# A change to a kernel

A Trainium2 kernel in Tile. Each change is traced through the code before it is run; then its result is given, and at the end why.

## The inputs

From the reference program:

~~~python
kernel_name = 'mk_seq_preln_d1_jaxref_r4_56402a'
_drawn_inputs = setup_inputs
def setup_inputs(seed: int=0):
    np.random.seed(seed)
    _w = jnp.asarray
    def _L0_attn_setup():
        import jax, jax.numpy as jnp
        import numpy as np
        EMBED_DIM = 512
        NUM_HEADS = 32
        HEAD_DIM = EMBED_DIM // NUM_HEADS
        BATCH = 2
        SEQ_LEN = 512
        key = jax.random.key(seed)
        ks = jax.random.split(key, 5)
        scale = 1.0 / np.sqrt(EMBED_DIM)
        x = jax.random.normal(ks[0], (BATCH, SEQ_LEN, EMBED_DIM), dtype=jnp.float32)
        Wq = jax.random.normal(ks[1], (EMBED_DIM, EMBED_DIM), dtype=jnp.float32) * scale
        Wk = jax.random.normal(ks[2], (EMBED_DIM, EMBED_DIM), dtype=jnp.float32) * scale
        Wv = jax.random.normal(ks[3], (EMBED_DIM, EMBED_DIM), dtype=jnp.float32) * scale
        Wo = jax.random.normal(ks[4], (EMBED_DIM, EMBED_DIM), dtype=jnp.float32) * scale
        return {'x': x, 'Wq': Wq, 'Wk': Wk, 'Wv': Wv, 'Wo': Wo}
    _L0_attn_in = _L0_attn_setup()
    def _L0_ffn_setup():
        import jax, jax.numpy as jnp
        import numpy as np
        HIDDEN = 512
        INTER = 1376
        LUT_SIZE = 16
        def _ghost_linear(x, idx, lut):
            w = lut[idx]
            return jnp.einsum('bsh,oh->bso', x, w)
        key = jax.random.key(seed)
        k_x, k_lut, k_g, k_u, k_d = jax.random.split(key, 5)
        x = jax.random.normal(k_x, (2, 1024, HIDDEN), dtype=jnp.float32)
        lut = jax.random.normal(k_lut, (LUT_SIZE,), dtype=jnp.float32) * 0.02
        gate_idx = jax.random.randint(k_g, (INTER, HIDDEN), 0, LUT_SIZE, dtype=jnp.int32)
        up_idx = jax.random.randint(k_u, (INTER, HIDDEN), 0, LUT_SIZE, dtype=jnp.int32)
        down_idx = jax.random.randint(k_d, (HIDDEN, INTER), 0, LUT_SIZE, dtype=jnp.int32)
        return {'x': x, 'lut': lut, 'gate_idx': gate_idx, 'up_idx': up_idx, 'down_idx': down_idx}
    _L0_ffn_in = _L0_ffn_setup()
    _d = {'L0_attn_x': _L0_attn_in['x'], 'L0_attn_Wq': _L0_attn_in['Wq'], 'L0_attn_Wk': _L0_attn_in['Wk'], 'L0_attn_Wv': _L0_attn_in['Wv'], 'L0_attn_Wo': _L0_attn_in['Wo'], 'L0_ffn_lut': _L0_ffn_in['lut'], 'L0_ffn_gate_idx': _L0_ffn_in['gate_idx'], 'L0_ffn_up_idx': _L0_ffn_in['up_idx'], 'L0_ffn_down_idx': _L0_ffn_in['down_idx']}
    _x0 = _d['L0_attn_x']
    _d['L0_attn_x'] = jax.random.normal(jax.random.fold_in(jax.random.key(seed), 1), (2, 2048, 512), dtype=_x0.dtype)
    del _x0
    return _d
def setup_inputs(seed=0):
    import zlib
    import numpy as np
    out = dict(_drawn_inputs(seed))
    spreads = {}
    factors = {}
    for name, (base, spread) in spreads.items():
        noise = np.random.default_rng([zlib.crc32(name.encode()), seed]).standard_normal(out[name].shape)
        drawn = base * np.exp(spread * noise) if base else spread * noise
        out[name] = jnp.asarray(drawn.astype(out[name].dtype))
    for name, factor in factors.items():
        out[name] = (out[name] * factor).astype(out[name].dtype)
    return out
~~~

## The kernel

This version passes the check below. Parts that the changes do not touch are left out, as marked.

~~~python
from contextlib import ExitStack
import concourse.bass as bass
import concourse.tile as tile
from concourse import mybir
from concourse._compat import with_exitstack
from concourse.masks import make_identity
F32 = mybir.dt.float32
BF16 = mybir.dt.bfloat16
I32 = mybir.dt.int32
I16 = mybir.dt.int16
AF = mybir.ActivationFunctionType
ALU = mybir.AluOpType
AX = mybir.AxisListType
ENG = mybir.EngineType
PSUM = bass.MemoryType.PSUM
DRAM = bass.MemoryType.DRAM
P = 128
H = 256
EPS = 1e-5
QK_SCALE = 0.25
@with_exitstack
def tile_attn_ffn(
# ... lines 23 to 34 left out
):
    nc = tc.nc
    B, S, E = x.shape
    KB = E // P
    NLUT = lut.shape[1]
    INTER = down_idx.shape[0]
    J = 4
    CH = J * P
    NCH = B * S // CH
    CPB = S // CH
    NBLK = NCH * J
    NPR = NCH // 2
    FT = [(f, min(P, INTER - f)) for f in range(0, INTER, P)]
    NFT = len(FT)
    NPAIR = NFT // 2
    assert E == 512 and NLUT == 16 and S % CH == 0 and NFT == 2 * NPAIR + 1
    assert B == 2 and NCH == 8
    Q = 32
# ... lines 53 to 56 left out
    )
    const = ctx.enter_context(tc.tile_pool(name="const", bufs=1))
    small = ctx.enter_context(tc.tile_pool(name="small", bufs=3))
    wdp = ctx.enter_context(tc.tile_pool(name="wdp", bufs=1))
    dram = ctx.enter_context(tc.tile_pool(name="dram", bufs=1, space=DRAM))
    ident = const.tile([P, P], F32, tag="ident", name="ident")
    lut_sb = const.tile([P, NLUT], F32, tag="lut", name="lut_sb")
    lut_x = const.tile([P, NLUT // 2], I32, tag="lutx", name="lut_x")
    eps_sb = const.tile([P, 1], F32, tag="eps", name="eps_sb")
    lut_i = lut_sb.bitcast(I32)
    wd = wdp.tile([P, NFT, E], F32, tag="wd", name="wd")
    nd = dram.tile([NCH, P, KB, J, P], F32, tag="nd", name="nd")
    xnd = dram.tile([NCH, P, KB, J, P], F32, tag="xnd", name="xnd")
    hd = dram.tile([NCH, NFT, P, CH], F32, tag="hd", name="hd")
    keep = tc.alloc_tile_pool(name="keep", bufs=1)
    def room(tag, name):
        return keep.tile([P, J, E], F32, tag=tag, name=name)
    wgu = tc.alloc_tile_pool(name="wgu", bufs=1)
    sums = tc.alloc_tile_pool(name="sums", bufs=10)
    gub = tc.alloc_tile_pool(name="gub", bufs=1, side="right")
    xnp = tc.alloc_tile_pool(name="xnp", bufs=1, side="right")
    def sub(dest, a, b):
        nc.vector.tensor_tensor(dest, a, b, ALU.subtract)
    def add(dest, a, b):
        nc.vector.tensor_tensor(dest, a, b, ALU.add)
    class Norm:
        def __init__(self, c, name, back=None):
            self.name, self.back = f"{name}{c}", back
            if back:
                self.std, self.mean = back.rstd, back.nmr
            self.rstd = const.tile([P, J], F32, tag=f"rstd_{self.name}", name=f"rstd_{self.name}")
            self.nmr = const.tile([P, J], F32, tag=f"nmr_{self.name}", name=f"nmr_{self.name}")
            self.minus, self.scale = -1.0, 1.0
        def stats(self, j, block):
            if j == 0:
                self.mv = small.tile([P, J, 2], F32, tag="mv", name=f"mv_{self.name}")
                self.r0 = small.tile([P, J], F32, tag="r0", name=f"r0_{self.name}")
                self.q = small.tile([P, J], F32, tag="q", name=f"q_{self.name}")
            st = small.tile([P, 6], F32, tag="st", name=f"st_{self.name}_{j}")
            nc.vector.bn_stats(st, block)
            nc.vector.bn_aggr(self.mv[:, j, :], st)
        def sums(self, j, total, block):
            if j == 0:
                self.mv = small.tile([P, J, 2], F32, tag="mv", name=f"mv_{self.name}")
                self.r0 = small.tile([P, J], F32, tag="r0", name=f"r0_{self.name}")
                self.q = small.tile([P, J], F32, tag="q", name=f"q_{self.name}")
            mean, var = self.mv[:, j, 0:1], self.mv[:, j, 1:2]
            junk = xnp.tile([P, E], BF16, tag="junk", name=f"junk_{self.name}_{j}", bufs=1)
            nc.scalar.mul(mean, total, -1.0 / E)
            nc.scalar.activation(junk, block, AF.Square, bias=mean, accum_out=var)
            self.minus, self.scale = 1.0, 1.0 / E
        def sqrt(self, a, b):
            nc.scalar.activation(self.r0[:, a:b], self.mv[:, a:b, 1], AF.Sqrt, bias=eps_sb, scale=self.scale)
        def first(self, block):
            self.xn = xnp.tile([P, KB, 2, P], F32, tag="xn", name=f"xn_{self.name}_0", bufs=2)
            x = block.rearrange("p (i e) -> p i e", i=KB)
            half = KB // 2
            self.rest(0, 1, lambda: nc.vector.tensor_scalar(
                self.xn[:, half:, 0, :], x[:, half:, :], self.mv[:, 0, 0:1], self.rstd[:, 0:1],
                ALU.subtract, ALU.mult,
            ))
            nc.scalar.activation(
                self.xn[:, :half, 0, :], x[:, :half, :], AF.Identity,
                bias=self.nmr[:, 0:1], scale=self.rstd[:, 0:1],
            )
        def rest(self, a, b, between=lambda: None):
            r0, q = self.r0[:, a:b], self.q[:, a:b]
            mean, var = self.mv[:, a:b, 0], self.mv[:, a:b, 1]
            rstd, nmr = self.rstd[:, a:b], self.nmr[:, a:b]
            stt = nc.vector.scalar_tensor_tensor
            nc.vector.reciprocal(r0, r0)
            if self.scale != 1.0:
                nc.vector.tensor_scalar_mul(var, var, self.scale)
            stt(q, var, EPS, r0, ALU.add, ALU.mult)
            stt(q, q, -0.5, r0, ALU.mult, ALU.mult)
            stt(rstd, q, 1.5, r0, ALU.add, ALU.mult)
            between()
            stt(nmr, mean, self.minus, rstd, ALU.mult, ALU.mult)
            if self.back:
                nc.vector.reciprocal(self.std[:, a:b], rstd)
                nc.vector.tensor_scalar_mul(self.mean[:, a:b], mean, -self.minus)
        def pair(self, j, block, quarters=False):
            if j % 2 == 0:
                self.xn = xnp.tile([P, KB, 2, P], F32, tag="xn", name=f"xn_{self.name}_{j}", bufs=2)
            to = self.xn[:, :, j % 2, :]
            if quarters:
                to = to.rearrange("p i (m a) -> p m i a", a=Q)
                block = block.rearrange("p (m i a) -> p m i a", i=KB, a=Q)
            else:
                block = block.rearrange("p (i e) -> p i e", i=KB)
            self.normed(j, block, to)
            return self.xn
        def store(self, j, dest):
            if j % 2:
                nc.scalar.dma_start(dest[:, :, j - 1 : j + 1, :], self.xn)
        def undone(self, j, xn, to):
            nc.scalar.activation(
                to.rearrange("p (m i a) -> p i m a", i=KB, a=Q),
                xn.rearrange("p i (m a) -> p i m a", a=Q), AF.Identity,
                bias=self.mean[:, j : j + 1], scale=self.std[:, j : j + 1],
            )
        def normed(self, j, block, to):
            nc.scalar.activation(
                to, block, AF.Identity, bias=self.nmr[:, j : j + 1],
                scale=self.rstd[:, j : j + 1],
            )
    class Job:
        def __init__(self, name, rows, cols, load, dest, after, gate):
            self.name, self.rows, self.cols = name, rows, cols
            self.load, self.dest, self.after, self.gate = load, dest, after, gate
        def fetch(self, queue=nc.gpsimd):
            self.idx = gub.tile([P, 512], I32, tag="idx", name=f"idx_{self.name}", bufs=2)[
                : self.rows, : self.cols
            ]
            self.load(queue, self.idx)
        def cast(self):
            self.b3 = self.bits("b3", 2)
            nc.scalar.copy(self.b3, self.idx)
        def bits(self, tag, bufs):
            t = gub.tile([P, 512], I16, tag=tag, name=f"{tag}_{self.name}", bufs=bufs)
            return t[: self.rows, : self.cols]
        def ops(self):
            rows, f, idx, b3 = self.rows, self.cols / 1024, self.idx, self.b3
            vec = nc.vector
            w = self.dest()
            b1, b2 = self.bits("b1", 1), self.bits("b2", 1)
            vec.tensor_scalar(b1, b3, 2, None, ALU.bitwise_and)
            vec.tensor_scalar(b2, b3, 4, None, ALU.bitwise_and)
            yield 0.2 + 0.54 * f
            vec.tensor_scalar(idx, idx, 31, 31, ALU.logical_shift_left, ALU.arith_shift_right)
            yield 0.1 + 0.55 * f
            vec.tensor_scalar(b3, b3, 8, None, ALU.bitwise_and)
            yield 0.1 + 0.27 * f
            masks = [None, b1, b2, b3]
            def pick(level, at, dest):
                if level == 1:
                    k = at // 2
                    vec.tensor_scalar(
                        dest.bitcast(I32), idx, lut_x[:rows, k : k + 1],
                        lut_i[:rows, at : at + 1], ALU.bitwise_and, ALU.bitwise_xor,
                    )
                    yield 0.2 + 0.55 * f
                    return
                yield from pick(level - 1, at, dest)
                half = 1 << (level - 1)
                t = gub.tile(
                    [P, 512], F32, tag="pick", name=f"{self.name}_{level}_{at}", bufs=3
                )[:rows, : self.cols]
                yield from pick(level - 1, at + half, t)
                vec.copy_predicated(dest, masks[level - 1], t)
                yield 0.1 + 1.17 * f
            yield from pick(4, 0, w)
            yield from self.after()
    gw, gu = {}, {}
    l2a, l2b = {}, {}
    passed = [0]
    def gate_job(f):
        f0, rows = FT[f]
        n = KB * rows
        def load(queue, idx):
            queue.dma_start(idx, gate_idx[:, KB * f0 : KB * f0 + n])
        def dest():
            t = wgu.tile([P, KB, P], F32, tag="wg", name=f"wg_{f}", bufs=3)
            gw[f] = t.rearrange("p k r -> p (k r)")[:, :n]
            return gw[f]
        def after():
            gw[f] = gw[f].rearrange("p (k r) -> p k r", k=KB)
            if f % 2 and f > 1:
                t = wgu.tile([P, 4, P], F32, tag="l", name=f"l_{f}", bufs=1)
                a11, a12 = gw[f - 1][:, 2, :], gw[f - 1][:, 3, :]
                a21, a22 = gw[f][:, 2, :], gw[f][:, 3, :]
                s1, s2, s3, s4 = (t[:, q, :] for q in range(4))
                for op, d, u, v in (
                    (add, s1, a21, a22), (sub, s2, s1, a11), (sub, s3, a11, a21), (sub, s4, a12, s2)
                ):
                    op(d, u, v)
                    yield 0.25
                l2a[f // 2] = {"22": a22, "S1": s1, "S2": s2, "S3": s3, "S4": s4}
        return Job(f"g{f}", P, n, load, dest, after, lambda: f < 3 + passed[0])
    def up_job(f):
        f0, rows = FT[f]
        n = KB * rows
        up = []
        def load(queue, idx):
            queue.dma_start(idx, up_idx[:, KB * f0 : KB * f0 + n])
        def dest():
            t = wgu.tile([P, KB, P], F32, tag="wu", name=f"wu_{f}", bufs=2)
            up.append(t.rearrange("p k r -> p (k r)")[:, :n])
            return up[0]
        def after():
            g, u = gw[f], up[0].rearrange("p (k r) -> p k r", k=KB)
            t = wgu.tile([P, 3, 2, P], F32, tag="s", name=f"s_{f}", bufs=2)
            a11, a12, a21, a22 = g[:, 0:2, :], g[:, 2:4, :], u[:, 0:2, :], u[:, 2:4, :]
            s1, s2, s4 = (t[:, q, :, :rows] for q in range(3))
            for op, d, v, w in (
                (add, s1, a21, a22), (sub, s2, s1, a11), (sub, a21, a11, a21), (sub, s4, a12, s2)
            ):
                op(d, v, w)
                yield 0.42
            gu[f] = {"11": a11, "12": a12, "S3": a21, "22": a22, "S1": s1, "S2": s2, "S4": s4}
            if f == NFT - 1:
                t = wgu.tile([P, 4, P], F32, tag="l", name=f"l_{f}", bufs=1)
                both, minus = t[:, 0, :rows], t[:, 1, :rows]
                add(both, a12[:, 0, :], a12[:, 1, :])
                nc.vector.tensor_scalar_mul(minus, a12[:, 0, :], -1.0)
                yield 0.42
                gu[f]["both"], gu[f]["minus"] = both, minus
        return Job(f"u{f}", P, n, load, dest, after, lambda: f < 2 + passed[0])
    def down_job(i):
        f0, rows = FT[i]
        return Job(
            f"wd{i}", rows, E, lambda queue, idx: queue.dma_start(idx, down_idx[f0 : f0 + rows, :]),
            lambda: wd[:rows, i, :], lambda: iter(()), lambda: True,
        )
    jobs = [job(f) for f in range(2) for job in (gate_job, up_job)]
    jobs += [down_job(i) for i in range(6)]
    for f in range(2, NFT - 1, 2):
        jobs += [gate_job(f), up_job(f), gate_job(f + 1), up_job(f + 1), down_job(5 + f // 2)]
    jobs += [gate_job(NFT - 1), up_job(NFT - 1), down_job(NFT - 1)]
    assert len(jobs) == 3 * NFT
    def looked_up():
        for i, job in enumerate(jobs):
            while not job.gate():
                yield None
            if i == 0:
                job.cast()
            for k, cost in enumerate(job.ops()):
                yield cost
                if k == 9 and i + 1 < len(jobs):
                    jobs[i + 1].cast()
            if i + 2 < len(jobs):
                jobs[i + 2].fetch()
    lookup = looked_up()
    owed = [0.0]
    def pump(us):
        owed[0] = min(owed[0] + us, 2 * us + 1.0)
        while owed[0] > 0:
            cost = next(lookup, None)
            if cost is None:
                return
            owed[0] -= cost
# ... lines 298 to 300 left out
    nc.sync.dma_start(xc[1], xr[1])
    nc.sync.dma_start(lut_sb, lut.to_broadcast([P, NLUT]))
    for c in range(2, 4):
        nc.sync.dma_start(xc[c], xr[c])
    jobs[0].fetch(nc.sync)
    for c in range(4, NCH):
        nc.sync.dma_start(xc[c], xr[c])
    jobs[1].fetch(nc.sync)
    def load_weight(src, tag, name):
        t = room(tag, name)
        nc.sync.dma_start(t, src.rearrange("(k p) f -> p k f", p=P))
        return t
    nc.gpsimd.memset(eps_sb, EPS)
    make_identity(nc, ident)
    nc.scalar.activation(small.tile([P, 1], F32, tag="warm", name="warm"), eps_sb, AF.Sqrt)
    pps = tc.alloc_tile_pool(name="pps", bufs=1, space=PSUM)
    def bank(name):
        return pps.tile([P, E], F32, tag="ps", name=name, bufs=8)
    idle = bank("idle")
    for i in range(3):
        nc.tensor.matmul(
            idle.rearrange("p (k r) -> p k r", k=KB), ident,
            ident.unsqueeze(1).to_broadcast([P, KB, P]), start=True, stop=True,
        )
    ln1 = [Norm(c, "a") for c in range(NCH)]
    ln2 = [Norm(c, "f", back=ln1[c]) for c in range(NCH)]
    gp = {}
    STORED = 3
# ... lines 329 to 341 left out
    class Operand(dict):
        def __init__(self, name, todo):
            self.name, self.todo = name, [lambda op=op: op() for op in todo]
        def new(self, tag):
            self[tag] = sums.tile([P, 2, H], F32, tag="e", name=f"{tag}_{self.name}")
            return self[tag]
    def left(t, name, order=("S2", "S4", "S1")):
        a11, a21 = t[:, 0:2, :H], t[:, 0:2, H:]
        a12, a22 = t[:, 2:4, :H], t[:, 2:4, H:]
        def s3():
            for tag in order:
                o.new(tag)
            sub(a21, a11, a21)
            o.update({"11": a11, "12": a12, "22": a22, "S3": a21})
# ... lines 356 to 363 left out
        def t3():
            for tag in order:
                o.new(tag)
            sub(b12, b22, b12)
            o.update({"11": b11, "21": b21, "22": b22, "T3": b12})
# ... lines 369 to 374 left out
    def gram_out(b):
        gs[b] = room(f"sq{b}", f"g_{b}")
        for i in range(KB):
            nc.scalar.copy(gs[b][:, i, i * P :], gp[b][i][:, i * P :])
    def gram_mirror(b):
        g, copies = gs[b], []
        for m in range(1, KB):
            ps = bank(f"gt_{b}_{m}")
            for i in range(m):
                nc.tensor.transpose(
                    ps[:, i * P : (i + 1) * P], g[:, i, m * P : (m + 1) * P], ident
                )
            copies.append(lambda d=g[:, m, : m * P], u=ps[:, : m * P]: nc.scalar.copy(d, u))
        return copies
    def stats1(c, *js):
        for j in js:
            ln1[c].stats(j, xc[c][:, j, :])
# ... lines 392 to 405 left out
    def second(a):
        stats1(1, a, a + 1)
        ln1[1].sqrt(a, a + 2)
        ln1[1].rest(a, a + 2)
    second(0)
    lut_pairs = lut_i.rearrange("p (k two) -> p k two", two=2)
    ahead = []
    to_store = [divmod(k, J) for k in range(STORED * J)]
    def n_stored():
        c, j = to_store.pop(0)
        t = sums.tile([P, E], F32, tag="e", name=f"n_{c}_{j}")
        ln1[c].normed(j, xc[c][:, j, :], t)
        nc.scalar.dma_start(nd[c][:, :, j, :], t.rearrange("p (i e) -> p i e", i=KB))
    for c in range(1, NCH):
        for j in range(J):
# ... lines 421 to 433 left out
            elif ahead and c > STORED + 2:
                for op in ahead[:4]:
                    op()
                del ahead[:4]
            else:
                pump(1.9)
            if c == 1 and j == 1:
                nc.vector.tensor_tensor(
                    lut_x, lut_pairs[:, :, 0], lut_pairs[:, :, 1], ALU.bitwise_xor
                )
            if c == CPB and j == 1:
                gram_out(0)
            if c == CPB + 1 and j == 3:
                wk_sb = load_weight(wk, "a0", "wk_sb")
                wq_sb = load_weight(wq, "a1", "wq_sb")
                wk_ops = right(wk_sb, "wk")
                ahead += wk_ops.todo
            if c == CPB and j == 3:
                copies = gram_mirror(0)
            if c == CPB + 1 and j == 1:
                for copy in copies:
                    copy()
                g_ops = [left(gs[0], "g_0")]
                ahead += g_ops[0].todo
    class Square:
        def __init__(self, a, b, dest, name):
            self.a, self.b, self.name = a, b, name
            self.c11, self.c12 = dest[:, 0:2, :H], dest[:, 0:2, H:]
            self.c21, self.c22 = dest[:, 2:4, :H], dest[:, 2:4, H:]
        def mm(self, ps, a, b, first):
            for m in range(2):
                for k in range(2):
                    nc.tensor.matmul(
                        ps[:, m, :], self.a[a][:, k, m * P : (m + 1) * P], self.b[b][:, k, :],
                        start=first and m == k == 0, stop=k == 1,
                        skip_group_check=not (first and m == 0),
                    )
        def view(self, tag):
            return bank(f"{tag}_{self.name}").rearrange("p (m h) -> p m h", m=2)
        def a1(self):
            self.u = self.view("ea")
            self.mm(self.u, "11", "11", True)
            nc.scalar.copy(self.c11, self.u)
        def c1(self):
            self.v = self.view("ec")
            self.mm(self.v, "S3", "T3", True)
            nc.scalar.copy(self.c22, self.v)
        def a2(self):
            self.mm(self.u, "S2", "T2", False)
            nc.scalar.copy(self.c21, self.u)
        def b1(self):
            w = self.view("eb")
            self.mm(w, "12", "21", True)
            add(self.c11, w, self.c11)
        def c2(self):
            self.mm(self.v, "22", "T4", False)
            add(self.c21, self.v, self.c21)
        def a3(self):
            self.mm(self.u, "S1", "T1", False)
            add(self.c22, self.u, self.c22)
        def a4(self):
            self.mm(self.u, "S4", "22", False)
            nc.scalar.copy(self.c12, self.u)
    before = [None]
    def square(a, b, dest, name, beside, rate=(0.7,) * 7):
        u = Square(a, b, dest, name)
        last, before[0] = before[0], u
        stages = [u.a1, u.c1, last.a4 if last else lambda: None, u.a2, u.b1, u.c2, u.a3]
        for i, stage in enumerate(stages):
            stage()
            for op in beside.get(i, ()):
                op()
            pump(rate[i])
    class Softmax:
        def __init__(self, a, name):
            self.a, self.name = a, name
            def cols(tag):
                return small.tile([P, KB], F32, tag=tag, name=f"{tag}_{name}")
            self.mx, self.nb, self.sum, self.inv = (cols(t) for t in ("mx", "nb", "sum", "inv"))
        def exp(self, h):
            r = slice(2 * h, 2 * h + 2)
            nc.vector.reduce_max(self.mx[:, r], self.a[:, r, :], axis=AX.X)
            nc.vector.tensor_scalar_mul(self.nb[:, r], self.mx[:, r], -QK_SCALE)
            for m in range(2 * h, 2 * h + 2):
                nc.scalar.activation(
                    self.a[:, m, :], self.a[:, m, :], AF.Exp, bias=self.nb[:, m : m + 1],
                    scale=QK_SCALE, accum_out=self.sum[:, m : m + 1],
                )
        def end(self, h):
            r = slice(2 * h, 2 * h + 2)
            nc.vector.reciprocal(self.inv[:, r], self.sum[:, r])
            for m in range(2 * h, 2 * h + 2):
                nc.scalar.activation(
                    self.a[:, m, :], self.a[:, m, :], AF.Copy, scale=self.inv[:, m : m + 1]
                )
# ... lines 529 to 574 left out
    def block(k):
        return xc[k // J][:, k % J, :]
    def reload(t, rows, queue):
        rows = rows.rearrange("(t b) i j e -> i b t (j e)", b=Q)
        t = t.rearrange("p t (j e) -> p t (j e)", e=P)
        for i in range(KB):
            queue.dma_start(t[i * Q : (i + 1) * Q], rows[i])
        return t.rearrange("p t (j m a) -> p j m t a", j=J, a=Q)
    def turn(to, t):
        nc.vector.transpose(to.rearrange("p m (t b) -> p m t b", b=Q), t)
    N_AT = ("a0", "a1", "a0", "a1", "a2", "a3", "a1", "a3")
    def n_load(c):
        nls[c] = reload(room(N_AT[c], f"nl_{c}"), nd[c], nc.sync)
    def n_turned(k):
        if k < NBLK:
            nTs[k] = sums.tile([P, KB, P], F32, tag="e", name=f"nT_{k}")
            turn(nTs[k], nls[k // J][:, k % J])
    def y_product(k):
        ys[k] = bank(f"y_{k}")
        m = m_sb[k // (J * CPB)]
        for i in range(KB):
            nc.tensor.matmul(
                ys[k], nTs[k][:, i, :], m[:, i, :], start=(i == 0), stop=(i == KB - 1)
            )
    def added(k):
        c, j = divmod(k, J)
        total = small.tile([P, 1], F32, tag="total", name=f"total_{k}")
        nc.vector.scalar_tensor_tensor(
            block(k), ys[k], 1.0, block(k), ALU.mult, ALU.add, accum_out=total
        )
        ln2[c].sums(j, total, block(k))
        if j == J - 1:
            ln2[c].sqrt(0, J)
    def f_normed(k):
        c, j = divmod(k, J)
        ln2[c].pair(j, block(k), quarters=True)
        ln2[c].store(j, xnd[c])
    def f_place(k):
        c, j = divmod(k, J)
        if j == 0:
            xb[c] = room(f"x{c - 1}" if c else "a0", f"xb_{c}")
        return xb[c][:, :, j * P : (j + 1) * P]
    def f_load(c):
        fls[c] = reload(room(f"x{c}", f"fl_{c}"), xnd[c], nc.gpsimd)
    def f_turned(k):
        turn(f_place(k), fls[k // J][:, k % J])
    def f_sums(p):
        r = {}
        def half(tag, h):
            if tag not in r:
                r[tag] = halves.get(tag)
                if r[tag] is None:
                    r[tag] = halves[tag] = room(tag, f"xT_{tag}")
            return r[tag][:, 2 * h : 2 * h + 2, :]
        t1, t2, t4 = (half(*at) for at in SUMS_AT[p])
# ... lines 630 to 641 left out
    SUMS_AT = [
# ... lines 643 to 647 left out
    LAG = 16
    def side(k):
# ... lines 650 to 659 left out
        if 0 <= k - LAG - 2 * J < 4:
            next(f_pairs[0])
    f_pairs = {p: f_sums(p) for p in range(NPR)}
    m_sb = [room(f"sq{b}", f"m_{b}") for b in range(B)]
    square(wv_ops, t1_ops[0], m_sb[0], "m_0", {4: t1_ops[1].todo[:2], 5: t1_ops[1].todo[2:]})
    square(wv_ops, t1_ops[1], m_sb[1], "m_1", {
        0: [lambda: n_load(0)], 4: [lambda: n_turned(0)],
    })
    for k in range(NBLK):
# ... lines 669 to 671 left out
        if k == 0:
            before[0].a4()
            n_turned(1)
            n_load(1)
        else:
            if k % J == 3 and k // J + 2 < NCH:
                n_load(k // J + 2)
            side(k)
        pump(1.6 if k < LAG else 1.0)
    pps.release()
    sums.release()
    ffn = tc.alloc_tile_pool(name="ffn", bufs=1, reuse_waits="tile")
    fps = tc.alloc_tile_pool(name="fps", bufs=1, space=PSUM, reuse_waits="tile")
    def psum(tag, name):
        return fps.tile([P, E], F32, tag=tag, name=name, bufs=1 if tag in "xy" else 2)
    def l2_sums(g):
        x11, x21 = xb[4 * g][:, 2, :], xb[4 * g][:, 3, :]
        x12, x22 = xb[4 * g + 2][:, 2, :], xb[4 * g + 2][:, 3, :]
        t = x2p.tile([P, 3, CH], F32, tag=f"l{g}", name=f"l2b_{g}")
        t1, t2, t4 = (t[:, q, :] for q in range(3))
        l2b[g] = {"11": x11, "21": x21, "22": x22, "T1": t1, "T2": t2, "T3": x12, "T4": t4}
        return [
            lambda: sub(t1, x12, x11), lambda: sub(t2, x22, t1),
            lambda: sub(x12, x22, x12), lambda: sub(t4, x21, t2),
        ]
    def mm(ps, pairs, first):
        for i, (lhsT, rhs) in enumerate(pairs):
            nc.tensor.matmul(
                ps, lhsT, rhs, start=first and i == 0, stop=i == len(pairs) - 1,
                skip_group_check=not first,
            )
    two = {}
    class GateUp:
        def __init__(self, f, p):
            self.f, self.p, self.rows = f, p, FT[f][1]
            self.name = f"{f}_{p}"
            self.role = 2 * (f % 2) + p % 2 if 1 < f < NFT - 1 else None
        def pairs(self, a, b):
            return [(gu[self.f][a][:, kk, :], xs[self.p][b][:, kk, :]) for kk in range(2)]
        def view(self, tag):
            return psum(tag, f"{tag}_g_{self.name}")[: self.rows, :]
        def temp(self, tag, bufs=1):
            t = ffn.tile([P, CH], F32, tag=tag, name=f"{tag}_{self.name}", bufs=bufs)
            return t[: self.rows, :]
        def store(self, h, c):
            nc.sync.dma_start(hd[c, self.f, : self.rows, :], h)
        def a1(self):
            self.a = self.view("a")
            mm(self.a, self.pairs("11", "11"), True)
            self.p1 = self.temp("p1")
            nc.scalar.copy(self.p1, self.a)
        def c1(self):
            self.c = self.view("c")
            mm(self.c, self.pairs("S3", "T3"), True)
            self.p7 = self.temp("p7")
            nc.scalar.copy(self.p7, self.c)
        def a2(self):
            mm(self.a, self.pairs("S2", "T2"), False)
            self.u2 = self.temp("u2")
            nc.scalar.copy(self.u2, self.a)
        def c2(self):
            mm(self.c, self.pairs("22", "T4"), False)
            add(self.u2, self.c, self.u2)
        def pair(self, a, b):
            return [(l2a[self.f // 2][a], l2b[self.p // 2][b])]
        def kept(self, tag):
            return x2p.tile([P, CH], F32, tag=f"{tag}{self.p // 2}", name=f"{tag}_{self.name}")
        def extra1(self):
            if self.role == 1:
                mm(two["x"], self.pair("S2", "T2"), False)
                two["r6", self.p // 2] = r6 = self.kept("r6")
                nc.scalar.copy(r6, two["x"])
            elif self.role == 2:
                two["y"] = self.view("y")
                mm(two["y"], self.pair("S3", "T3"), True)
                r5 = two["r5", self.p // 2]
                add(r5, two["y"], r5)
        def extra2(self):
            if self.role == 1:
                mm(two["x"], self.pair("S1", "T1"), False)
                two["r5", self.p // 2] = r5 = self.kept("r5")
                nc.scalar.copy(r5, two["x"])
        def b(self):
            self.h0 = h0 = self.temp("h0", 2)
            g = self.p // 2
            if self.role is None:
                b = self.view("b")
                if self.f == NFT - 1 and self.p % 2:
                    x22, t3 = l2b[g]["22"], l2b[g]["T3"]
                    w = gu[self.f]
                    mm(b, [(w["both"], x22), (w["minus"], t3)], True)
                else:
                    mm(b, self.pairs("12", "21"), True)
                add(h0, b, self.p1)
            elif self.role == 0:
                two["x"] = self.view("x")
                mm(two["x"], [(gw[self.f][:, 2, :], l2b[g]["11"])], True)
                b = self.view("b")
                mm(b, [(gw[self.f][:, 3, :], l2b[g]["21"])], True)
                add(h0, two["x"], self.p1)
                add(h0, b, h0)
            elif self.role == 1:
                mm(two["x"], self.pair("S4", "22"), False)
                add(h0, two["x"], self.p1)
            elif self.role == 2:
                mm(two["y"], self.pair("22", "T4"), False)
                add(h0, two["r6", g], self.p1)
                add(h0, two["y"], h0)
            else:
                add(h0, two["r5", g], self.p1)
            nc.scalar.activation(h0, h0, AF.Silu)
        def a3(self):
            mm(self.a, self.pairs("S1", "T1"), False)
            self.c22 = self.temp("c22")
            add(self.c22, self.a, self.p7)
        def first(self):
            nc.vector.tensor_tensor(self.h0, self.h0, self.u2, ALU.mult)
            self.store(self.h0, 2 * self.p)
        def a4(self):
            mm(self.a, self.pairs("S4", "22"), False)
            self.h1 = self.temp("h1", 2)
            nc.scalar.activation(self.h1, self.a, AF.Silu)
        def end(self):
            nc.vector.tensor_tensor(self.h1, self.h1, self.c22, ALU.mult)
            self.store(self.h1, 2 * self.p + 1)
    class Line:
        def __init__(self, between):
            self.last, self.between = None, between
        def run(self, u, final=False):
            u.a1()
            self.between()
# ... lines 803 to 805 left out
            last, self.last = self.last, u
            if last is not None:
                last.a4()
                self.between()
# ... lines 810 to 812 left out
            u.c2()
            if last is not None:
                last.end()
            self.between()
            one, two = (u.a3, u.b) if final else (u.b, u.a3)
            one()
            self.between()
            two()
            u.first()
            self.between()
        def flush(self):
            self.last.a4()
            self.last.end()
            self.last = None
    todo = []
    def between():
        if todo:
            todo.pop(0)()
            pump(0.3)
        else:
            pump(1.0)
    def late(i, turned=(), pair=None):
        def ops():
            if i < 8:
                side(NBLK + i)
            for k in turned:
                f_turned(k)
            if pair is not None:
                next(f_pairs[pair])
        todo.append(ops)
# ... lines 843 to 849 left out
    hps = {}
    def down_sums(pool):
        ops = []
        for i in range(NPAIR):
            t = pool.tile([P, 3, H], F32, tag=f"t{i}", name=f"dT_{i}")
            t1, t2, t4 = (t[:, q, :] for q in range(3))
            b11, b12 = wd[:, 2 * i, :H], wd[:, 2 * i, H:]
            b21, b22 = wd[:, 2 * i + 1, :H], wd[:, 2 * i + 1, H:]
            wd_ops.append(
                {"11": b11, "T3": b12, "21": b21, "22": b22, "T1": t1, "T2": t2, "T4": t4}
            )
            ops += [
                lambda v=(t1, b12, b11): sub(*v), lambda v=(t2, b22, t1): sub(*v),
                lambda v=(b12, b22, b12): sub(*v), lambda v=(t4, b21, t2): sub(*v),
            ]
        return ops
    class Hidden:
        ROOMS = [("a0", "x0", "a1"), ("a2", "a3", "x3")]
        def __init__(self, c):
            self.c = c
            self.tiles = []
            for i in range(NPAIR):
                h = hps[c % 2].tile([P, 2, CH], F32, tag=f"h{i}", name=f"h_{c}_{i}")
                nc.sync.dma_start(h, hd[c, 2 * i : 2 * i + 2].rearrange("o p t -> p o t"))
                self.tiles.append(h)
        def rest_of(self):
            c, rows = self.c, FT[NFT - 1][1]
            self.hr = hps[c % 2].tile([P, CH], F32, tag="hr", name=f"hr_{c}")[:rows]
            nc.sync.dma_start(self.hr, hd[c, NFT - 1, :rows, :])
        def sums(self):
            c, rows = self.c, FT[NFT - 1][1]
            places = []
            for tag in self.ROOMS[c % 2]:
                t = room(tag, f"hs_{c}_{tag}").rearrange("p j (q h) -> p (j q) h", h=H)
                places += [t[:, 0:3, :], t[:, 3:6, :]]
            self.pairs, ops = [], []
            for h, s in zip(self.tiles, places):
                a11, a21 = h[:, 0, :H], h[:, 0, H:]
                a12, a22 = h[:, 1, :H], h[:, 1, H:]
                s1, s2, s4 = (s[:, q, :] for q in range(3))
                self.pairs.append(
                    {"11": a11, "12": a12, "S3": a21, "22": a22, "S1": s1, "S2": s2, "S4": s4}
                )
                ops += [
                    lambda v=(s1, a21, a22): add(*v), lambda v=(s2, s1, a11): sub(*v),
                    lambda v=(a21, a11, a21): sub(*v), lambda v=(s4, a12, s2): sub(*v),
                ]
            h, s = self.hr, places[NPAIR][:rows, 0, :]
            self.rest = {"1": h[:, :H], "2": h[:, H:], "12": s}
            ops.append(lambda v=(s, h[:, :H], h[:, H:]): sub(*v))
            return ops
    class Down:
        def __init__(self, h, jj):
            self.h, self.c, self.jj, self.name = h, h.c, jj, f"{h.c}_{jj}"
            self.r = []
            if h.c % 2 == 0 and jj == 0:
                for q in range(2):
                    rows_in[q] = room(f"x{1 + q}", f"r_{h.c}_{q}")
            if not normed_in:
                normed_in.append(room("sq0", "xn_back"))
            self.n = [normed_in[0][:, 2 * jj + i, :] for i in range(2)]
            self.n = [t.rearrange("p (i e) -> p i e", i=KB) for t in self.n]
            for i, j in enumerate((jj, 2 + jj)):
                nc.sync.dma_start(self.n[i], xnd[h.c][:, :, j, :])
                self.r.append(rows_in[h.c % 2][:, 2 * jj + i, :])
        def rows(self):
            for i, j in enumerate((self.jj, 2 + self.jj)):
                ln2[self.c].undone(j, self.n[i], self.r[i])
        def at(self, a):
            return a[:, self.jj * P : (self.jj + 1) * P]
        def pairs(self, a, b):
            return [(self.at(self.h.pairs[i][a]), wd_ops[i][b]) for i in range(NPAIR)]
        def rest(self, a, b):
            rows = FT[NFT - 1][1]
            w = wd[:rows, NFT - 1, :]
            return [(self.at(self.h.rest[a]), w[:, :H] if b == "1" else w[:, H:])]
        def view(self, tag):
            return psum(tag, f"{tag}_d_{self.name}")[:, :H]
        def temp(self, tag):
            return dtp.tile([P, H], F32, tag="dt", name=f"{tag}_d_{self.name}")
        def onto(self, r, e, v):
            q = self.r[r][:, e * H : (e + 1) * H]
            add(q, q, v)
        def store_half(self, e):
            o, r = outr[self.c][:, self.jj, :], self.r[0]
            if self.c < NCH - 1 or self.jj == 0:
                if e:
                    nc.sync.dma_start(o, r)
            else:
                nc.sync.dma_start(o[:, e * H : (e + 1) * H], r[:, e * H : (e + 1) * H])
        def a1(self):
            self.a = self.view("a")
            mm(self.a, self.pairs("11", "11"), True)
            p1 = self.temp("p1")
            nc.scalar.copy(p1, self.a)
            self.onto(0, 0, p1)
        def c1(self):
            self.cc = self.view("c")
            mm(self.cc, self.pairs("S3", "T3"), True)
            p7 = self.temp("p7")
            nc.scalar.copy(p7, self.cc)
            self.onto(1, 1, p7)
        def a2(self):
            mm(self.a, self.pairs("S2", "T2"), False)
            u2 = self.temp("u2")
            nc.scalar.copy(u2, self.a)
            self.onto(1, 0, u2)
        def c2(self):
            mm(self.cc, self.pairs("22", "T4") + self.rest("2", "1"), False)
            self.onto(1, 0, self.cc)
        def b(self):
            b = self.view("b")
            mm(b, self.pairs("12", "21") + self.rest("1", "1"), True)
            self.onto(0, 0, b)
            self.store_half(0)
        def a3(self):
            mm(self.a, self.pairs("S1", "T1") + self.rest("2", "2"), False)
            self.onto(1, 1, self.a)
            nc.sync.dma_start(outr[self.c][:, 2 + self.jj, :], self.r[1])
        def a4(self):
            mm(self.a, self.pairs("S4", "22") + self.rest("12", "2"), False)
            self.onto(0, 1, self.a)
            self.store_half(1)
        def first(self):
            pass
        extra1 = extra2 = first
        def end(self):
            pass
    rows_in, normed_in = {}, []
    def by_two(ops):
        return [
            lambda v=ops[i : i + 2]: [op() for op in v] for i in range(0, len(ops), 2)
        ]
    units = [(0, 0), (1, 0), (0, 1), (0, 2), (0, 3), (1, 1), (1, 2), (1, 3)]
    units += [(f, p) for f in range(2, NFT) for p in range(NPR)]
    line = Line(between)
    for f, p in units:
        while f not in gu or 1 < f < NFT - 1 and p and f // 2 not in l2a:
            next(lookup)
        assert p in xs
        if f == NFT - 1 and p == 0:
            assert not todo and next(lookup, None) is None
            x2p.release()
            gub.release()
            for name in ("hp0", "dT"):
                hps[name] = tc.alloc_tile_pool(
                    name=name, bufs=1, side="right", reuse_waits="tile"
                )
            hps[0] = hps["hp0"]
            h = Hidden(0)
            todo += by_two(down_sums(hps["dT"]))
        if f == NFT - 1 and p == 1:
            h.rest_of()
            todo += by_two(h.sums())
        if f == NFT - 1 and p == 3:
            units = [Down(h, 0)]
        line.run(GateUp(f, p), final=(f, p) == (NFT - 1, NPR - 1))
        if p == NPR - 1:
            passed[0] = f + 1
        if (f, p) == (1, 1):
            xnp.release()
            x2p = tc.alloc_tile_pool(name="x2p", bufs=1, side="right", reuse_waits="tile")
        if f == 1 and p % 2:
            todo += l2_sums(p // 2)
    for op in todo:
        op()
    todo.clear()
    dtp = hps["dt"] = None
    for c in range(NCH):
        nxt = None
        for jj in range(2):
            if c == 0 and jj == 0:
                units[0].rows()
                line.flush()
                ffn.release()
                wgu.release()
                hps[1] = tc.alloc_tile_pool(name="hp1", bufs=1, reuse_waits="tile")
                dtp = tc.alloc_tile_pool(name="dt", bufs=6, reuse_waits="tile")
# ... lines 1028 to 1031 left out
            if jj == 0:
                units.append(Down(h, 1))
            elif nxt is not None:
                units.append(Down(nxt, 0))
                todo += by_two(nxt.sums())
            line.run(u, final=nxt is None and jj == 1)
            if units:
                units[0].rows()
        for op in todo:
            op()
        todo.clear()
        h = nxt
    line.flush()
    for pool in (dtp, hps[1], keep, hps["dT"], hps["hp0"]):
        pool.release()
    fps.release()
_ORDER = ["x", "wq", "wk", "wvT", "wo", "lut", "gate_idx", "up_idx", "down_idx"]
def _by_blocks(idx):
    import numpy as np
    blocks = []
    for f in range(0, idx.shape[0], P):
        b = idx[f : f + P]
        blocks.append(b.reshape(b.shape[0], -1, P).transpose(2, 1, 0).reshape(P, -1))
    return np.ascontiguousarray(np.concatenate(blocks, axis=1))
def kernel(**inputs):
# ... lines 1057 to 1073 left out
    for name in _ORDER:
        v = np.ascontiguousarray(given[name])
        arrays[f"in_{name}_dram"] = v
        args.append(
            nc.dram_tensor(
# ... lines 1079 to 1081 left out
    out = nc.dram_tensor("out_0_dram", a["L0_attn_x"].shape, F32, kind="ExternalOutput").ap()
# ... lines 1083 to 1087 left out
~~~

## The check

Each version is built for the chip and then run in the instruction-level simulator with its race detector on. The run must end, and the outputs must be finite and agree with the reference within bounds. A version can fail by a data race, a semaphore race, a deadlock, NaN or inf, wrong values, a read of memory that it has not written, or a refusal by the build. The simulator fills memory that was never written with NaN and refuses most reads of bytes that still belong to an earlier tile. Tile gives a tile its slot at its first write; tiles of one tag take their slots in the order in which the code first writes them, while other ready work may be reordered; a deadlock over slots is found when the kernel is built. The race detector takes semaphore waits and drains, with what follows from them, as order. Queue order serves between TensorE's matmuls and transposes, except in the row-tile case below; on another engine it does not order a compute instruction's write after an earlier compute instruction's read, whatever the distance. It also counts as data races, when nothing orders them, two engines on one PSUM bank and 32-partition quadrant, reads included; two matmuls from different row tiles of one tiling mode into one bank and quadrant; and two Pool instructions in which different Q7 cores both read or both write the same 16 partitions, the cores being counted from each operand's start partition. A wait on an engine's compute instruction covers its earlier compute instructions. Most reads of SBUF or PSUM bytes last written under another tensor's name are refused, padding included.

## Change 1, to the kernel above

~~~diff
--- before.py
+++ after.py
@@ -63,6 +63,8 @@
     lut_sb = const.tile([P, NLUT], F32, tag="lut", name="lut_sb")
     lut_x = const.tile([P, NLUT // 2], I32, tag="lutx", name="lut_x")
     eps_sb = const.tile([P, 1], F32, tag="eps", name="eps_sb")
+    lut_h = const.tile([P, NLUT, 2], F32, tag="luth", name="lut_h")
+    lut_d = const.tile([P, NLUT // 2, 2], F32, tag="lutd", name="lut_d")
     lut_i = lut_sb.bitcast(I32)
     wd = wdp.tile([P, NFT, E], F32, tag="wd", name="wd")
     nd = dram.tile([NCH, P, KB, J, P], F32, tag="nd", name="nd")
@@ -161,6 +163,7 @@
                 scale=self.rstd[:, j : j + 1],
             )
     class Job:
+        scalar = False
         def __init__(self, name, rows, cols, load, dest, after, gate):
             self.name, self.rows, self.cols = name, rows, cols
             self.load, self.dest, self.after, self.gate = load, dest, after, gate
@@ -176,6 +179,54 @@
             t = gub.tile([P, 512], I16, tag=tag, name=f"{tag}_{self.name}", bufs=bufs)
             return t[: self.rows, : self.cols]
         def ops(self):
+            return self.shared_ops() if self.scalar else self.vector_ops()
+        def shared_ops(self):
+            rows, f, b3 = self.rows, self.cols / 1024, self.b3
+            vec = nc.vector
+            w = self.dest()
+            b0, b1, b2 = self.bits("b0", 1), self.bits("b1", 1), self.bits("b2", 1)
+            def by_bit0(at, dest):
+                d = dest.bitcast(I16).rearrange("p (c h) -> p c h", h=2)
+                for h in range(2):
+                    nc.scalar.activation(
+                        d[:, :, h], b0, AF.Identity, bias=lut_h[:rows, at, h : h + 1],
+                        scale=lut_d[:rows, at // 2, h : h + 1],
+                    )
+            def temp(tag, bufs=1):
+                t = gub.tile([P, 512], F32, tag=tag, name=f"{tag}_{self.name}", bufs=bufs)
+                return t[:rows, : self.cols]
+            def both(mask, dest, t):
+                vec.copy_predicated(dest, mask, t)
+                return 0.15 + 1.17 * f
+            vec.tensor_scalar(b0, b3, 1, None, ALU.bitwise_and)
+            vec.tensor_scalar(b1, b3, 2, None, ALU.bitwise_and)
+            by_bit0(0, w)
+            t0 = temp("k1", 2)
+            by_bit0(2, t0)
+            yield 0.54
+            vec.tensor_scalar(b2, b3, 4, None, ALU.bitwise_and)
+            vec.tensor_scalar(b3, b3, 8, None, ALU.bitwise_and)
+            t4, t6 = temp("k2"), temp("k1", 2)
+            by_bit0(4, t4)
+            by_bit0(6, t6)
+            yield 0.54
+            t8 = temp("k3")
+            by_bit0(8, t8)
+            yield both(b1, w, t0)
+            t10 = temp("k1", 2)
+            by_bit0(10, t10)
+            yield both(b1, t4, t6)
+            yield both(b2, w, t4)
+            t12 = temp("k2")
+            by_bit0(12, t12)
+            t14 = temp("k1", 2)
+            by_bit0(14, t14)
+            yield both(b1, t8, t10)
+            yield both(b1, t12, t14)
+            yield both(b2, t8, t12)
+            yield both(b3, w, t8)
+            yield from self.after()
+        def vector_ops(self):
             rows, f, idx, b3 = self.rows, self.cols / 1024, self.idx, self.b3
             vec = nc.vector
             w = self.dest()
@@ -200,7 +251,8 @@
                 yield from pick(level - 1, at, dest)
                 half = 1 << (level - 1)
                 t = gub.tile(
-                    [P, 512], F32, tag="pick", name=f"{self.name}_{level}_{at}", bufs=3
+                    [P, 512], F32, tag="k" + str(level - 1), name=f"{self.name}_{level}_{at}",
+                    bufs=2 if level == 2 else 1,
                 )[:rows, : self.cols]
                 yield from pick(level - 1, at + half, t)
                 vec.copy_predicated(dest, masks[level - 1], t)
@@ -209,7 +261,9 @@
             yield from self.after()
     gw, gu = {}, {}
     l2a, l2b = {}, {}
+    whole = set()
     passed = [0]
+    ended = [0]
     def gate_job(f):
         f0, rows = FT[f]
         n = KB * rows
@@ -221,17 +275,8 @@
             return gw[f]
         def after():
             gw[f] = gw[f].rearrange("p (k r) -> p k r", k=KB)
-            if f % 2 and f > 1:
-                t = wgu.tile([P, 4, P], F32, tag="l", name=f"l_{f}", bufs=1)
-                a11, a12 = gw[f - 1][:, 2, :], gw[f - 1][:, 3, :]
-                a21, a22 = gw[f][:, 2, :], gw[f][:, 3, :]
-                s1, s2, s3, s4 = (t[:, q, :] for q in range(4))
-                for op, d, u, v in (
-                    (add, s1, a21, a22), (sub, s2, s1, a11), (sub, s3, a11, a21), (sub, s4, a12, s2)
-                ):
-                    op(d, u, v)
-                    yield 0.25
-                l2a[f // 2] = {"22": a22, "S1": s1, "S2": s2, "S3": s3, "S4": s4}
+            whole.add(f)
+            yield 0.1
         return Job(f"g{f}", P, n, load, dest, after, lambda: f < 3 + passed[0])
     def up_job(f):
         f0, rows = FT[f]
@@ -254,26 +299,22 @@
                 op(d, v, w)
                 yield 0.42
             gu[f] = {"11": a11, "12": a12, "S3": a21, "22": a22, "S1": s1, "S2": s2, "S4": s4}
-            if f == NFT - 1:
-                t = wgu.tile([P, 4, P], F32, tag="l", name=f"l_{f}", bufs=1)
-                both, minus = t[:, 0, :rows], t[:, 1, :rows]
-                add(both, a12[:, 0, :], a12[:, 1, :])
-                nc.vector.tensor_scalar_mul(minus, a12[:, 0, :], -1.0)
-                yield 0.42
-                gu[f]["both"], gu[f]["minus"] = both, minus
-        return Job(f"u{f}", P, n, load, dest, after, lambda: f < 2 + passed[0])
+        return Job(f"u{f}", P, n, load, dest, after, lambda: f < 2 + ended[0])
     def down_job(i):
         f0, rows = FT[i]
         return Job(
             f"wd{i}", rows, E, lambda queue, idx: queue.dma_start(idx, down_idx[f0 : f0 + rows, :]),
             lambda: wd[:rows, i, :], lambda: iter(()), lambda: True,
         )
+    SHARED = 6
     jobs = [job(f) for f in range(2) for job in (gate_job, up_job)]
     jobs += [down_job(i) for i in range(6)]
     for f in range(2, NFT - 1, 2):
         jobs += [gate_job(f), up_job(f), gate_job(f + 1), up_job(f + 1), down_job(5 + f // 2)]
     jobs += [gate_job(NFT - 1), up_job(NFT - 1), down_job(NFT - 1)]
     assert len(jobs) == 3 * NFT
+    for job in jobs[SHARED:]:
+        job.scalar = True
     def looked_up():
         for i, job in enumerate(jobs):
             while not job.gate():
@@ -282,7 +323,7 @@
                 job.cast()
             for k, cost in enumerate(job.ops()):
                 yield cost
-                if k == 9 and i + 1 < len(jobs):
+                if k == (5 if job.scalar else 9) and i + 1 < len(jobs):
                     jobs[i + 1].cast()
             if i + 2 < len(jobs):
                 jobs[i + 2].fetch()
@@ -441,6 +482,11 @@
                 nc.vector.tensor_tensor(
                     lut_x, lut_pairs[:, :, 0], lut_pairs[:, :, 1], ALU.bitwise_xor
                 )
+                nc.vector.tensor_copy(
+                    lut_h, lut_sb.bitcast(I16).rearrange("p (e h) -> p e h", h=2)
+                )
+                by_two = lut_h.rearrange("p (k two) h -> p k two h", two=2)
+                sub(lut_d, by_two[:, :, 1, :], by_two[:, :, 0, :])
             if c == CPB and j == 1:
                 gram_out(0)
             if c == CPB + 1 and j == 3:
@@ -694,6 +740,24 @@
             lambda: sub(t1, x12, x11), lambda: sub(t2, x22, t1),
             lambda: sub(x12, x22, x12), lambda: sub(t4, x21, t2),
         ]
+    def l2_left(f):
+        t = wgu.tile([P, 4, P], F32, tag="l", name=f"l_{f}", bufs=1)
+        if f == NFT - 1:
+            a12 = gu[f]["12"]
+            both, minus = (t[:, q, : FT[f][1]] for q in range(2))
+            gu[f]["both"], gu[f]["minus"] = both, minus
+            return [
+                lambda: add(both, a12[:, 0, :], a12[:, 1, :]),
+                lambda: nc.vector.tensor_scalar_mul(minus, a12[:, 0, :], -1.0),
+            ]
+        a11, a12 = gw[f][:, 2, :], gw[f][:, 3, :]
+        a21, a22 = gw[f + 1][:, 2, :], gw[f + 1][:, 3, :]
+        s1, s2, s3, s4 = (t[:, q, :] for q in range(4))
+        l2a[f // 2] = {"22": a22, "S1": s1, "S2": s2, "S3": s3, "S4": s4}
+        return [
+            lambda: add(s1, a21, a22), lambda: sub(s2, s1, a11),
+            lambda: sub(s3, a11, a21), lambda: sub(s4, a12, s2),
+        ]
     def mm(ps, pairs, first):
         for i, (lhsT, rhs) in enumerate(pairs):
             nc.tensor.matmul(
@@ -789,6 +853,8 @@
             self.store(self.h0, 2 * self.p)
         def a4(self):
             mm(self.a, self.pairs("S4", "22"), False)
+            if self.p == NPR - 1:
+                ended[0] = self.f + 1
             self.h1 = self.temp("h1", 2)
             nc.scalar.activation(self.h1, self.a, AF.Silu)
         def end(self):
@@ -984,9 +1050,11 @@
     units += [(f, p) for f in range(2, NFT) for p in range(NPR)]
     line = Line(between)
     for f, p in units:
-        while f not in gu or 1 < f < NFT - 1 and p and f // 2 not in l2a:
+        while f not in gu or f > 1 and min(f + 1, NFT - 1) not in whole:
             next(lookup)
         assert p in xs
+        if 1 < f < NFT - 1 and f % 2 == 0 and p == 0:
+            todo += l2_left(f)
         if f == NFT - 1 and p == 0:
             assert not todo and next(lookup, None) is None
             x2p.release()
@@ -997,7 +1065,7 @@
                 )
             hps[0] = hps["hp0"]
             h = Hidden(0)
-            todo += by_two(down_sums(hps["dT"]))
+            todo += by_two(l2_left(f) + down_sums(hps["dT"]))
         if f == NFT - 1 and p == 1:
             h.rest_of()
             todo += by_two(h.sums())
~~~

### Trace

1. Hunks in order.
- Const tags `luth` [P,16,2] and `lutd` [P,8,2], F32.
- `Job.scalar` and `shared_ops`: int16 tag `b0`, F32 tags `k1` (2 slots), `k2`, `k3`, with ScalarE writing int16 halves of F32 tiles.
- `pick` tiles move from tag `pick` (3 slots) to `k1`/`k2`/`k3`.
- `whole` and `ended` are added. The level-two left sums leave `gate_job`, and `both`/`minus` leave `up_job`. The up gate becomes `f < 2 + ended[0]`.
- `SHARED = 6`, and the cast happens at k 5 for scalar jobs.
- `lut_h` and `lut_d` are computed at c 1, j 1, and the name `by_two` is bound there.
- `l2_left` allocates tag `l`. `a4` sets `ended`.
- The unit loop waits on `whole` and queues `l2_left` into `todo`.

2. Is the name `by_two` broken? The AP is bound in the c loop and used on the next line. `def by_two(ops)` executes later, before `todo += by_two(...)`. The rebinding is harmless.

3. Is the lookup arithmetic exact? `lut_sb.bitcast(I16)` is [P,32], seen as 16 entries by 2 halves. `tensor_copy` converts to fp32 integers in [-32768, 32767]. `lut_d[k] = lut_h[2k+1] - lut_h[2k]` is at most 65535 in size, exact in fp32. ScalarE computes func(scale * in + bias) as a single-rounding multiply-add, as the Trainium skill's ScalarE activation page says. With b0 in {0,1} this gives h[at] or h[at+1] exactly, which fits int16. The output view `(c h)` with h=2 writes both halves, so every byte of the destination is filled. Index `lut_d[:rows, at // 2, h]` for at = 0, 2, ..., 14 gives 0..7, in range. The arithmetic holds.

4. Does the selection tree pick correctly? b0, b1 and b2 are taken before `b3` is overwritten by `& 8`. Bit 1 merges (0,2), (4,6), (8,10), (12,14); bit 2 merges (w,t4), (t8,t12); bit 3 merges (w,t8). The tree is complete. Int16 masks with F32 data are the form the old code used. Partial shapes: rows 96 for wd10, and n = 4*96 = 384 for g10 and u10. Both views are contiguous.

5. Slots inside one scalar job. `k1`: t0 in slot 0, t6 in slot 1, t10 after `both(b1, w, t0)`, t14 after `both(b1, t4, t6)`. `k2`: t4, then t12 after `both(b2, w, t4)`. `k3`: t8, read last at `both(b3, w, t8)`. Each new first write follows the last read of the slot's earlier tile in the code. The repeated name `k1_<job>` is unusual, but each call makes its own tile. In vector jobs level 4 uses `k3`, level 3 `k2`, level 2 `k1`, so nested tiles never share a tag, and the slot counts agree with the scalar form. Every wait points backward.

6. Cast and fetch. Scalar yields are 0,1 (setup), 2..8 (seven merges), then `after`. k == 5 exists, and `jobs[i+1].cast()` uses the second `b3` slot. `fetch` of job i+2 takes the `idx` slot of job i, already cast. A scalar job never reads `idx` after its cast. Job 5 is vector with 18 yields, so k == 9 casts job 6. `lut_h` is written at c 1, j 1, long before six vector jobs can finish at 1.9 per pump.

7. Do the gates starve the unit loop?
- f=2: needs u2 and g3. u2 needs ended >= 1, set by `a4` of (0,3), issued inside the run of (1,1). g3 needs passed >= 1, set after (0,3). Job order g2, u2, g3 puts u3 later.
- f=3: u3 needs ended >= 2, set in the run of (2,0). g4 needs passed >= 2, set after (1,3).
- f=4: u4 needs ended >= 3, from (3,0); g5 needs passed >= 3.
- f=9: g10 needs passed >= 8, met. f=10: u10 needs ended >= 9, set in (9,0).
No `next(lookup)` loop can spin forever.

8. Does `assert not todo and next(lookup, None) is None` hold at (10,0)? At (9,0), wd9 and g10 are already done. Left are u10 (about 6.2 + 1.7) and wd10 (about 6.2). Five `between` calls per run are visible, so four runs pump at least 20 less the part before the gate opens at the third call, roughly 18 against 14.2. The left-out lines of `run` can only add calls. `todo` received nothing since (8,0). The assertion holds, with modest margin.

9. Are the moved sums emitted before their readers? At (2,0) `todo` holds l2_sums(1), 4 ops, then l2_left(2), 4 ops. Five visible pops in (2,0) leave three in the worst case: S2, S3, S4. At (2,1), S2 is read in `extra1`, which sits in left-out lines of `run`. The visible calls after `a1` and after `last.a4()` pop S2 and S3, and the one after `last.end()` pops S4 before `b`. If `extra1` follows `a2`, as its accumulation onto `x` suggests, the order holds. Any remainder from `late` is unseen, but xs[3] must be finished by unit (0,3), three units before (1,3). For f = 4, 6, 8 the queue starts empty, so five pops cover four ops. At f=10 the first pair is `both` and `minus`, popped in (10,0) and read in `b` of (10,1).

10. Lifetimes. `l_f` is last read in role 2 at (f+1,2), before `l_{f+2}` is written in (f+2,0). The gate tile of g_f is reused by g_{f+3}, gated on passed >= f+1; `l2_left` reads lie in (even,0), and "22" of the odd tile is last read in (odd,2). `wu` and `s` of f are reused by u_{f+2} only after `a4`'s matmuls are in the code, stricter than before.

11. Space, since growth meets a tight layout. In bytes: keep 14*8192 = 114688, wdp 22528, wgu 18432, ffn 16384, gub 4096+2048+3072+8192 = 17408, x2p 12288+8192 = 20480; sum 209920. Const padded to 32 bytes is 1856; small, 10 visible tags by 3 by 32, is 960. Total 212736 against about 208 KiB. The later phase, hp0 22528 plus dT 15360 = 37888, equals gub plus x2p, so the old kernel already reached this peak less 192 bytes. It fits by only about 100 bytes on the visible tags; unseen small tags could erode that.

12. Engines and races. Int16 in and out in SBUF is legal on ScalarE, and no PSUM write is narrow. Tile orders the ScalarE writes against the VectorE merges.

13. Weighing: no fault is found. The riskiest new access is the `S2` read in `extra1` at (2,1), closed by FIFO pops in `between`; the space total is second, closed by the equal hp0 plus dT peak. The forecast is a pass.

Verdict before the run: it passes the check (chance of passing: 82 in 100).

### Result

The version passed the check. It also gave the right result on a Trainium2 chip.

## Why change 1 passed

A near version deadlocked:

~~~text
DeadlockException: Deadlock detected!
Tile l_10_4468 (needed by I-4469, InstTensorTensor from kernel.py::83) is waiting for a slot of tag 'l' of pool 'wgu' (bufs=1); all of that tag's slots are held by l_9_4033.
If the tiles on a line above must be live at the same time, raise bufs= for their tag or give some of them another tag.
  line 1146, in kernel: with tile.TileContext(nc) as tc:
~~~

From that version to this one (the hunks that bear on the fault; 2 others are left out):

~~~diff
--- before.py
+++ after.py
@@ -275,15 +276,6 @@
         def after():
             gw[f] = gw[f].rearrange("p (k r) -> p k r", k=KB)
-            if f % 2 and f > 1:
-                t = wgu.tile([P, 4, P], F32, tag="l", name=f"l_{f}", bufs=1)
-                a11, a12 = gw[f - 1][:, 2, :], gw[f - 1][:, 3, :]
-                a21, a22 = gw[f][:, 2, :], gw[f][:, 3, :]
-                s1, s2, s3, s4 = (t[:, q, :] for q in range(4))
-                for op, d, u, v in (
-                    (add, s1, a21, a22), (sub, s2, s1, a11), (sub, s3, a11, a21), (sub, s4, a12, s2)
-                ):
-                    op(d, u, v)
-                    yield 0.25
-                l2a[f // 2] = {"22": a22, "S1": s1, "S2": s2, "S3": s3, "S4": s4}
+            whole.add(f)
+            yield 0.1
         return Job(f"g{f}", P, n, load, dest, after, lambda: f < 3 + passed[0])
     def up_job(f):
@@ -308,11 +300,4 @@
                 yield 0.42
             gu[f] = {"11": a11, "12": a12, "S3": a21, "22": a22, "S1": s1, "S2": s2, "S4": s4}
-            if f == NFT - 1:
-                t = wgu.tile([P, 4, P], F32, tag="l", name=f"l_{f}", bufs=1)
-                both, minus = t[:, 0, :rows], t[:, 1, :rows]
-                add(both, a12[:, 0, :], a12[:, 1, :])
-                nc.vector.tensor_scalar_mul(minus, a12[:, 0, :], -1.0)
-                yield 0.42
-                gu[f]["both"], gu[f]["minus"] = both, minus
         return Job(f"u{f}", P, n, load, dest, after, lambda: f < 2 + ended[0])
     def down_job(i):
@@ -756,4 +741,22 @@
             lambda: sub(x12, x22, x12), lambda: sub(t4, x21, t2),
         ]
+    def l2_left(f):
+        t = wgu.tile([P, 4, P], F32, tag="l", name=f"l_{f}", bufs=1)
+        if f == NFT - 1:
+            a12 = gu[f]["12"]
+            both, minus = (t[:, q, : FT[f][1]] for q in range(2))
+            gu[f]["both"], gu[f]["minus"] = both, minus
+            return [
+                lambda: add(both, a12[:, 0, :], a12[:, 1, :]),
+                lambda: nc.vector.tensor_scalar_mul(minus, a12[:, 0, :], -1.0),
+            ]
+        a11, a12 = gw[f][:, 2, :], gw[f][:, 3, :]
+        a21, a22 = gw[f + 1][:, 2, :], gw[f + 1][:, 3, :]
+        s1, s2, s3, s4 = (t[:, q, :] for q in range(4))
+        l2a[f // 2] = {"22": a22, "S1": s1, "S2": s2, "S3": s3, "S4": s4}
+        return [
+            lambda: add(s1, a21, a22), lambda: sub(s2, s1, a11),
+            lambda: sub(s3, a11, a21), lambda: sub(s4, a12, s2),
+        ]
     def mm(ps, pairs, first):
         for i, (lhsT, rhs) in enumerate(pairs):
@@ -1061,5 +1066,5 @@
             hps[0] = hps["hp0"]
             h = Hidden(0)
-            todo += by_two(down_sums(hps["dT"]))
+            todo += by_two(l2_left(f) + down_sums(hps["dT"]))
         if f == NFT - 1 and p == 1:
             h.rest_of()
~~~

The most fragile place is the single slot of tag `l` in `wgu`. The tile made for pair 8/9 is last read in role 2 at unit (9,2), by `self.pair("S3", "T3")` in `extra1`. If its successor `l_10` is written earlier in the code than that read, the build deadlocks when VectorE work that the read needs is queued behind that write; written later, it is safe.

In the near version `up_job` wrote `l_10` from the lookup stream, under the gate `f < 2 + ended[0]`. That gate opens at `a4` of (8,3), inside the run of (9,0). A shared u10 costs about 5.2, and its four sums 1.7, so `pump(1.0)` likely reached `add(both, ...)` before (9,2). The message says `l_10_4468`, needed by I-4469, an InstTensorTensor, waits while `l_9_4033` holds the only slot. VectorE work that (9,2) needs was then likely queued behind that add; the message does not name the pair.

Here `l2_left(f)` makes the tile. Its f = 10 ops enter `todo` only at (10,0), through `by_two(l2_left(f) + down_sums(hps["dT"]))`, after every read of `l_8`. In the kernel before the change the u10 gate opened about as early, after (8,3). The rule comes from the message and the check: a tile needs a free slot at its first write, whatever the pace.

The trace in hindsight. The forecast was right. Step 10 decided it: "`l_f` is last read in role 2 at (f+1,2), before `l_{f+2}` is written in (f+2,0)"; for `l_10` the same placing holds.

False: step 8, "u10 (about 6.2 + 1.7)": with 384 columns it is 5.2 + 1.7, so 13.1 in all with wd10. False: step 10, "`l2_left` reads lie in (even,0)": for f = 2, the pops of (2,0) do not reach S4, which is left for (2,1). Step 13 ranked the S2 read and the space above the slot.

Steps 8 and 9 rested on left-out lines of `run`, and step 11 on visible tags. The pass settles the assertion, the S2 order and the fit in the build.

To carry over. When a producer runs from a paced side stream and its tag has one slot, check that its first write comes after the last read of the previous tile at the fastest pace its gate allows. Recheck this when the stream's jobs get cheaper.
